# A change to a kernel

A Trainium2 kernel in raw Bass for eight cores. Each change is traced through the code before it is run; then its result is given, and at the end why.

## The inputs

From the reference program:

~~~python
kernel_name = 'mk_seq_preln_d1_jaxref_1024_888129'
def setup_inputs(seed: int = 0):
    np.random.seed(seed)
    _w = jnp.asarray
    def _L0_attn_setup():
        import jax, jax.numpy as jnp
        import numpy as np
        B, N, DIM = (2, 4096, 1024)
        H, DH, F = (16, 64, 256)
        key = jax.random.key(seed)
        ks = jax.random.split(key, 12)
        s = 1.0 / np.sqrt(DIM)
        inp = {'x': jax.random.normal(ks[0], (B, N, DIM), jnp.float32), 'Wq': jax.random.normal(ks[1], (DIM, H * DH), jnp.float32) * s, 'bq': jax.random.normal(ks[2], (H * DH,), jnp.float32) * 0.02, 'Wk': jax.random.normal(ks[3], (DIM, H * DH), jnp.float32) * s, 'bk': jax.random.normal(ks[4], (H * DH,), jnp.float32) * 0.02, 'Wv': jax.random.normal(ks[5], (DIM, H * DH), jnp.float32) * s, 'bv': jax.random.normal(ks[6], (H * DH,), jnp.float32) * 0.02, 'Wproj': jax.random.normal(ks[7], (H * DH, DIM), jnp.float32) * s, 'bproj': jax.random.normal(ks[8], (DIM,), jnp.float32) * 0.02, 'wq_feat': jax.random.normal(ks[9], (DH, F), jnp.float32) / np.sqrt(DH), 'wk_feat': jax.random.normal(ks[10], (DH, F), jnp.float32) / np.sqrt(DH)}
        return inp
    _L0_attn_in = _L0_attn_setup()
    def _L0_ffn_setup():
        import jax, jax.numpy as jnp
        import numpy as np
        D_MODEL = 1024
        D_FF = 4096
        NUM_EXPERTS = 8
        B, N = (16, 1024)
        key = jax.random.key(seed)
        ks = jax.random.split(key, 7)
        s_in = 1.0 / np.sqrt(D_MODEL)
        s_ff = 1.0 / np.sqrt(D_FF)
        return {'x': jax.random.normal(ks[0], (B, N, D_MODEL), dtype=jnp.float32), 'Wr': jax.random.uniform(ks[1], (D_MODEL, NUM_EXPERTS), jnp.float32, -s_in, s_in), 'br': jax.random.uniform(ks[2], (NUM_EXPERTS,), jnp.float32, -s_in, s_in), 'W1': jax.random.uniform(ks[3], (NUM_EXPERTS, D_MODEL, D_FF), jnp.float32, -s_in, s_in), 'b1': jax.random.uniform(ks[4], (NUM_EXPERTS, D_FF), jnp.float32, -s_in, s_in), 'W2': jax.random.uniform(ks[5], (NUM_EXPERTS, D_FF, D_MODEL), jnp.float32, -s_ff, s_ff), 'b2': jax.random.uniform(ks[6], (NUM_EXPERTS, D_MODEL), jnp.float32, -s_ff, s_ff)}
    _L0_ffn_in = _L0_ffn_setup()
    _d = {
        "L0_attn_x": _L0_attn_in["x"],
        "L0_attn_Wq": _L0_attn_in["Wq"],
        "L0_attn_bq": _L0_attn_in["bq"],
        "L0_attn_Wk": _L0_attn_in["Wk"],
        "L0_attn_bk": _L0_attn_in["bk"],
        "L0_attn_Wv": _L0_attn_in["Wv"],
        "L0_attn_bv": _L0_attn_in["bv"],
        "L0_attn_Wproj": _L0_attn_in["Wproj"],
        "L0_attn_bproj": _L0_attn_in["bproj"],
        "L0_attn_wq_feat": _L0_attn_in["wq_feat"],
        "L0_attn_wk_feat": _L0_attn_in["wk_feat"],
        "L0_ffn_Wr": _L0_ffn_in["Wr"],
        "L0_ffn_br": _L0_ffn_in["br"],
        "L0_ffn_W1": _L0_ffn_in["W1"],
        "L0_ffn_b1": _L0_ffn_in["b1"],
        "L0_ffn_W2": _L0_ffn_in["W2"],
        "L0_ffn_b2": _L0_ffn_in["b2"],
    }
    _x0 = _d["L0_attn_x"]
    _d["L0_attn_x"] = jax.random.normal(jax.random.fold_in(jax.random.key(seed), 1), (8, 8192, 1024), dtype=_x0.dtype)
    del _x0
    return _d
~~~

## The kernel

This version passes the check below. Parts that the changes do not touch are left out, as marked.

~~~python
import contextlib
import numpy as np
import ml_dtypes
import concourse.bass as bass
import concourse.mybir as mybir
from concourse.bass_utils import run_bass_kernel_spmd
F32 = mybir.dt.float32
BF16 = mybir.dt.bfloat16
I32 = mybir.dt.int32
AF = mybir.ActivationFunctionType
ALU = mybir.AluOpType
AXX = mybir.AxisListType.X
N_CORES = 8
SEQ = 8192
D = 1024
H = 16
FD = 256
DFF = 4096
NEXP = 8
TG = 512
NG = SEQ // TG
NSUB = SEQ // 128
NU = 8 * NG
TC = 256
NCT = SEQ // TC
LAG_Q = 7
LAG_N = 10
LAG_P = 18
RING = 11
NSLOT = NU + LAG_P + 8
Y_ACT = range(52, 63)
KB = 1024
SMALL0 = 16512
MAIN0 = 20352
MAIN_END = MAIN0 + 204 * KB
# ... lines 36 to 42 left out
def build_program():
    nc = bass.Bass("TRN2", target_bir_lowering=False)
    x_d = nc.dram_tensor("x", [SEQ, D], F32, kind="ExternalInput")
    wq_d = nc.dram_tensor("wq", [D, D], F32, kind="ExternalInput")
    wk_d = nc.dram_tensor("wk", [D, D], F32, kind="ExternalInput")
    wv_d = nc.dram_tensor("wv", [D, D], F32, kind="ExternalInput")
    wp_d = nc.dram_tensor("wp", [D, D], F32, kind="ExternalInput")
    bc_d = nc.dram_tensor("bcols", [128, 16], F32, kind="ExternalInput")
    bvr_d = nc.dram_tensor("bvrep", [128, D], F32, kind="ExternalInput")
    bpr_d = nc.dram_tensor("bprep", [128, D], F32, kind="ExternalInput")
    wqf_d = nc.dram_tensor("wqf", [128, FD], F32, kind="ExternalInput")
    wkf_d = nc.dram_tensor("wkf", [128, FD], F32, kind="ExternalInput")
    wr_d = nc.dram_tensor("wr", [128, 512], F32, kind="ExternalInput")
    rc_d = nc.dram_tensor("rconst", [128, 24], F32, kind="ExternalInput")
    w1_d = nc.dram_tensor("w1", [NEXP * D, DFF], F32, kind="ExternalInput")
    b1_d = nc.dram_tensor("b1", [NEXP * 128, 32], F32, kind="ExternalInput")
    w2_d = nc.dram_tensor("w2", [NEXP * DFF, D], F32, kind="ExternalInput")
    b2_d = nc.dram_tensor("b2", [NEXP, D], F32, kind="ExternalInput")
    eye_d = nc.dram_tensor("eyebf", [128, 128], BF16, kind="ExternalInput")
    eyef_d = nc.dram_tensor("eyef", [128, 128], F32, kind="ExternalInput")
    out_d = nc.dram_tensor("out", [SEQ, D], F32, kind="ExternalOutput")
    x1_scr = nc.dram_tensor("x1scr", [SEQ, D], F32, kind="Internal")
    xn_scr = nc.dram_tensor("xnscr", [NG, 128, 8, TG], BF16, kind="Internal")
    y_scr = nc.dram_tensor("yscr", [SEQ, D], BF16, kind="Internal")
    di_scr = nc.dram_tensor("discr", [2 * NG, 64, 64], F32, kind="Internal")
    ctx = contextlib.ExitStack()
    def at(name, shape, dt, off):
        return nc.alloc_sbuf_tensor_at(name, shape, dt, offset=off)
    small_at = [SMALL0]
    def small(name, shape, dt):
        n = 4 * int(np.prod(shape[1:]))
        t = at(name, shape, dt, small_at[0])
        small_at[0] += (n + 31) // 32 * 32
        assert small_at[0] <= MAIN0
        return t
    def main(name, shape, dt, kb):
        return at(name, shape, dt, MAIN0 + int(kb * KB))
    def sem(name):
        return ctx.enter_context(nc.semaphore(name))
    epscol = small("epscol", [128, 1], F32)
    eyef = small("eyef_s", [128, 128], F32)
    ones128 = small("ones128", [128, 128], F32)
    part = small("part", [128, 1], F32)
    ones32 = small("ones32", [128, 32], BF16)
    rc = small("rconst_s", [128, 24], F32)
# ... lines 88 to 100 left out
    lnv = [small(f"lnv{i}", [128, 4], F32) for i in range(2)]
    rstd = [small(f"rstd{i}", [128, 4], F32) for i in range(2)]
    bsty = small("bsty", [128, 48], F32)
    mvy = small("mvy", [128, 8], F32)
    lnvy = small("lnvy", [128, 4], F32)
    rstdy = small("rstdy", [128, 4], F32)
    nmy = small("nmy", [128, 4], F32)
    nmry = small("nmry", [128, 4], F32)
    wk = main("wk_s", [128, 8, D], BF16, 0)
    wv = main("wv_s", [128, 8, D], BF16, 16)
    wq = main("wq_s", [128, 8, D], BF16, 32)
    wp = main("wp_s", [128, 8, D], BF16, 48)
    xnT = [main(f"xnT{i}", [128, 8, TG], BF16, 64 + 8 * i) for i in range(2)]
    kT = main("kT", [128, 8, TG], BF16, 80)
    v = [main(f"v{i}", [128, 4, H, 65], BF16, 88 + 8.125 * i) for i in range(2)]
    kp = [main(f"kp{i}", [128, 2, 1024], BF16, 104.25 + 4 * i) for i in range(2)]
    ctxacc = main("ctxacc", [65, H * FD], F32, 112.25)
    xa = [main(f"xa{i}", [128, D], F32, 128.25 + 4 * i) for i in range(8)]
    xn = [main(f"xn{i}", [128, 4, D], BF16, 160.25 + 8 * i) for i in range(2)]
    bvrep = main("bvrep_s", [128, D], F32, 176.25)
    dinvb = main("dinvb", [128, 8, TG], F32, 0)
    attT = [main(f"attT{i}", [128, 8, TG], BF16, 16 + 8 * i) for i in range(2)]
    qT = main("qT", [128, 8, TG], BF16, 80)
    xb = [main(f"xb{i}", [128, D], F32, 88 + 4 * i) for i in range(8)]
    wr = main("wr_s", [128, 512], F32, 120)
    qp = [main(f"qp{i}", [128, 2048], BF16, 128.25 + 4 * i) for i in range(RING)]
    y = [main(f"y{i}", [128, D], BF16, 172.25 + 2 * i) for i in range(8)]
    b0 = 188.25
    eye = main("eye", [128, 128], BF16, b0)
    wqf = main("wqf_s", [128, FD], BF16, b0 + 0.25)
    wkf = main("wkf_s", [128, FD], BF16, b0 + 0.75)
    ctxT = main("ctxT", [128, 32, 64], BF16, b0 + 1.25)
    ks = main("ks", [128, 32, 32], BF16, b0 + 5.25)
    bprep = main("bprep_s", [128, D], F32, b0 + 7.25)
    dsb = main("dsb", [128, TG], F32, b0 + 11.25)
    dre = main("dre", [64, 64], F32, b0 + 13.25)
    drr = main("drr", [64, 64], F32, b0 + 13.5)
    w1 = main("w1_s", [128, 8, DFF], BF16, 0)
    ytc = [main(f"ytc{i}", [128, 8, TC], BF16, 64 + 4 * i) for i in range(3)]
    x1c = [main(f"x1c{i}", [128, D], F32, 76 + 4 * i) for i in range(3)]
    b2rep = main("b2rep", [128, D], F32, 88)
# ... lines 142 to 145 left out
    PF = [ctx.enter_context(nc.psum_tensor(f"pf{i}", [128, 1024], F32)) for i in range(2)]
    PK = ctx.enter_context(nc.psum_tensor("pk", [128, 512], F32))
    PV = ctx.enter_context(nc.psum_tensor("pv", [128, 512], F32))
    PC = ctx.enter_context(nc.psum_tensor("pc", [128, 512], F32))
    PT = ctx.enter_context(nc.psum_tensor("pt", [128, 512], F32))
    PTb = [b.bitcast(BF16) for b in (PT[:, :], PC[:, :], PF[1][:, 0:512], PF[1][:, 512:1024])]
    PD = PC[:, :]
    PX = [PV[:, :], PK[:, :]]
# ... lines 154 to 175 left out
    s_xst = [sem(f"s_xst{i}") for i in range(2)]
    s_kmm = sem("s_kmm")
    s_kev = sem("s_kev")
    s_vmm = sem("s_vmm")
    s_vev = sem("s_vev")
    s_kf = sem("s_kf")
    s_kexp = sem("s_kexp")
    s_ctx = sem("s_ctx")
    s_cev = sem("s_cev")
    s_ctf = sem("s_ctf")
    s_cfin = sem("s_cfin")
    s_xnl = [sem(f"s_xnl{i}") for i in range(2)]
    s_qmm = sem("s_qmm")
    s_qev = sem("s_qev")
    s_qf = sem("s_qf")
    s_qexp = sem("s_qexp")
    s_dmm = sem("s_dmm")
    s_dadd = sem("s_dadd")
    s_dre = sem("s_dre")
    s_drc = sem("s_drc")
    s_dist = sem("s_dist")
    s_dbc = [sem(f"s_dbc{i}") for i in range(2)]
    s_n = sem("s_n")
    s_att = sem("s_att")
    s_pr = sem("s_pr")
    s_xb = [sem(f"s_xb{i}") for i in range(8)]
    s_xbp = sem("s_xbp")
    s_x1 = sem("s_x1")
    s_x1st = [sem(f"s_x1st{i}") for i in range(8)]
    s_vy = sem("s_vy")
    s_rstdy = sem("s_rstdy")
    s_yd = sem("s_y_dve")
    s_ya = sem("s_y_act")
    s_nmr = sem("s_nmr")
    s_ysm = sem("s_ysm")
    s_wr = sem("s_wr")
    s_yst = [sem(f"s_yst{i}") for i in range(8)]
    s_rdve = sem("s_router_dve")
    s_rpe = sem("s_router_pe")
    s_idx = sem("s_idx")
    s_gb1 = sem("s_gb1")
    s_gb2 = sem("s_gb2")
# ... lines 218 to 226 left out
    N_CONST = 3
    def wait_y(eng, n):
        if n in Y_ACT:
            eng.wait_ge(s_ya, n - Y_ACT[0] + 1)
        elif n < Y_ACT[0]:
            eng.wait_ge(s_yd, n + 1)
        else:
            eng.wait_ge(s_yd, n + 1 - len(Y_ACT))
    def sp_prog(sp):
        def load_xa(n):
            if n >= 8:
                sp.wait_ge(s_aff, n - 7)
            sp.dma_start(out=xa[n % 8][:, :], in_=x_d[n * 128:(n + 1) * 128, :]
                         ).then_inc(s_xa[n % 8], 16)
        def load_xn(g):
            sp.wait_ge(s_xst[g % 2], 16 * (NG // 2))
            if g < 2:
                sp.wait_ge(s_vmm, 8 * (NG - 1 + g))
            else:
                sp.wait_ge(s_qmm, 8 * (g - 1))
            sp.dma_start(out=xnT[g % 2][:, :, :], in_=xn_scr[g]).then_inc(s_xnl[g % 2], 16)
        sp.dma_start(out=eye[:, :], in_=eye_d[:, :]).then_inc(s_eye, 16)
        for n in range(4):
            load_xa(n)
        sp.dma_start(out=bcols[:, :], in_=bc_d[:, :]).then_inc(s_bc, 16)
        sp.wait_ge(s_wk[1], 16)
        sp.dma_start(out=bvrep[:, :], in_=bvr_d[:, :]).then_inc(s_bv, 16)
# ... lines 254 to 258 left out
        sp.dma_start(out=bprep[:, :], in_=bpr_d[:, :]).then_inc(s_const, 16)
        sp.dma_start(out=eyef[:, :], in_=eyef_d[:, :]).then_inc(s_const, 16)
        sp.dma_start(out=rc[:, :], in_=rc_d[:, :]).then_inc(s_const, 16)
        for g in range(NG):
            if 4 <= g + 2 < NG:
                for s in range(4):
                    load_xa(4 * (g + 2) + s)
            if g < 2:
                sp.wait_ge(s_tev, 8 * (g + 1))
            else:
                for s in range(4):
                    sp.wait_ge(s_aff, 4 * g + s + 1)
                    if s == 0:
                        sp.wait_ge(s_kmm, 8 * (g - 1))
                        sp.wait_ge(s_vmm, 8 * (g - 1))
                        sp.wait_ge(s_xst[g % 2], 16 * (g // 2))
                    sp.dma_start_transpose(out=xnT[g % 2][:, :, s * 128:(s + 1) * 128],
                                           in_=xn[g % 2][:, s, :]).then_inc(s_xtr[g % 2], 16)
                sp.wait_ge(s_xtr[g % 2], 64 * (g // 2))
            sp.dma_start(out=xn_scr[g], in_=xnT[g % 2][:, :, :]).then_inc(s_xst[g % 2], 16)
        load_xn(0)
        load_xn(1)
        for u in range(NSLOT + 1):
            if u % 8 == 1 and 2 <= (u + 15) // 8 < NG:
                load_xn((u + 15) // 8)
            if u % 2 == 1 and 0 <= (u - LAG_P + 8) // 2 < NSUB:
                n = (u - LAG_P + 8) // 2
                if n < 8:
                    sp.wait_ge(s_cfin, 8)
                else:
                    wait_y(sp, n - 8)
                    sp.wait_ge(s_x1st[n % 8], 16 * (n // 8))
                sp.dma_start(out=xb[n % 8][:, :], in_=x_d[n * 128:(n + 1) * 128, :]
                             ).then_inc(s_xb[n % 8], 16)
            if u % 2 == 1 and 0 <= (u - LAG_P - 2) // 2 < NSUB:
                n = (u - LAG_P - 2) // 2
                sp.wait_ge(s_x1, 2 * n + 2)
                sp.dma_start(out=x1_scr[n * 128:(n + 1) * 128, :], in_=xb[n % 8][:, :]
                             ).then_inc(s_x1st[n % 8], 16)
            w = u - LAG_P - 6
            if w >= 0 and w % 4 < 2 and w // 4 < NSUB // 2:
                n = 2 * (w // 4) + w % 4
                wait_y(sp, n)
                sp.dma_start(out=y_scr[n * 128:(n + 1) * 128, :], in_=y[n % 8][:, :]
                             ).then_inc(s_yst[n % 8], 16)
            if u == 3:
                sp.wait_ge(s_cfin, 8)
                sp.dma_start(out=wr[:, :], in_=wr_d[:, :]).then_inc(s_wr, 16)
            if u in (NU + 9, NU + 11, NU + 13):
                if u == NU + 9:
                    sp.wait_ge(s_qmm, NU)
                    sp.wait_ge(s_qf, 2 * NU)
                load_yt(sp, (u - NU - 9) // 2)
        sp.wait_ge(s_gw1[2], 16)
        for n in range(3):
            load_x1(sp, n)
        for t in range(NCT):
# ... lines 316 to 318 left out
            for n in (2 * t, 2 * t + 1):
                sp.wait_ge(s_oc, 2 * n + 2)
                sp.dma_start(out=out_d[n * 128:(n + 1) * 128, :], in_=x1c[n % 3][:, :]
                             ).then_inc(s_ost[n % 3], 16)
                if n + 3 < NSUB:
                    sp.wait_ge(s_ost[n % 3], 16 * (n // 3 + 1))
                    load_x1(sp, n + 3)
        for i in range(3):
            sp.wait_ge(s_ost[i], 16 * len(range(i, NSUB, 3)))
    def load_yt(sp, t):
        for n in (2 * t, 2 * t + 1):
            sp.wait_ge(s_yst[n % 8], 16 * (n // 8 + 1))
        sp.dma_start_transpose(out=ytc[t % 3][:, :, :], in_=y_scr[t * TC:(t + 1) * TC, :]
                               ).then_inc(s_ytc[t % 3], 16)
    def load_x1(sp, n):
        sp.wait_ge(s_x1st[n % 8], 16 * (n // 8 + 1))
        sp.dma_start(out=x1c[n % 3][:, :], in_=x1_scr[n * 128:(n + 1) * 128, :]
                     ).then_inc(s_x1c[n % 3], 16)
    def act_prog(act):
        n_ln = [0]
        def rstd_of(s_var, n_var, var, ln, out, s_out):
            act.wait_ge(s_var, n_var)
            act.activation(ln, var, AF.Ln, bias=epscol[:, :], scale=1.0).then_inc(s_ln, 1)
            n_ln[0] += 1
            act.wait_ge(s_ln, n_ln[0])
            act.activation(out, ln, AF.Exp, bias=0.0, scale=-0.5).then_inc(s_out, 1)
        def rstd_0(s):
            rstd_of(s_va, s + 1, mv[0][:, 2 * s + 1:2 * s + 2], lnv[0][:, s:s + 1],
                    rstd[0][:, s:s + 1],
                    s_rstd)
        def rstd_a(g):
            rstd_of(s_va, 4 * (g + 1), mv[g % 2][:, 1:8:2], lnv[g % 2][:, 0:4],
                    rstd[g % 2][:, 0:4], s_rstd)
        def rstd_y(j):
            s = 2 * (j % 2)
            rstd_of(s_vy, 2 * (j + 1), mvy[:, 2 * s + 1:2 * s + 4:2], lnvy[:, s:s + 2],
                    rstdy[:, s:s + 2], s_rstdy)
        def apply_y(n):
            s = n % 4
            c = 2 * (n - Y_ACT[0])
            act.activation(nmy[:, s:s + 1], mvy[:, 2 * s:2 * s + 1], AF.Copy, bias=0.0,
                           scale=-1.0).then_inc(s_nmr, 1)
            act.wait_ge(s_rstdy, n // 2 + 1)
            act.wait_ge(s_nmr, c + 1)
            act.activation(nmry[:, s:s + 1], nmy[:, s:s + 1], AF.Identity, bias=0.0,
                           scale=rstdy[:, s:s + 1]).then_inc(s_nmr, 1)
            act.wait_ge(s_nmr, c + 2)
            act.wait_ge(s_ysm, (n - 8) // 2 + 1)
            act.wait_ge(s_yst[n % 8], 16 * (n // 8))
            act.activation(y[n % 8][:, :], xb[n % 8][:, :], AF.Identity,
                           bias=nmry[:, s:s + 1], scale=rstdy[:, s:s + 1]).then_inc(s_ya, 1)
        def d_regroup(hf):
            act.wait_ge(s_dadd, hf + 1)
            if hf >= 1:
                act.wait_ge(s_drc, hf)
            act.dma_start(out=dre[:, :],
                          in_=dsb[0:128:16, :].rearrange("h (a b) -> h a b", b=64)
                          ).then_inc(s_dre, 16)
        def d_store(hf):
            act.wait_ge(s_drc, hf + 1)
            act.dma_start(out=di_scr[hf], in_=drr[:, :]).then_inc(s_dist, 16)
        def d_spread(hf):
            h0 = 4 * (hf % 2)
            act.wait_ge(s_dist, 16 * (hf + 1))
            if hf == 0:
                act.wait_ge(s_kmm, NU)
            if hf >= 2:
                act.wait_ge(s_att, 4 * (hf - 1))
            for par in range(2):
                act.dma_start(out=dinvb[64 * par:64 * par + 64, h0:h0 + 4, :],
                              in_=di_scr[hf, 32 * par:32 * par + 32, :]
                              .rearrange("(c a) b -> c (a b)", a=8).partition_broadcast(64)
                              ).then_inc(s_dbc[hf % 2], 16)
        def t_ev(g, p):
            n, s, half = 8 * g + p, p // 2, p % 2
            act.wait_ge(s_tp, n + 1)
            act.activation(xnT[g][:, 4 * half:4 * half + 4, s * 128:(s + 1) * 128],
                           PTb[n % 4][:, 0:512].rearrange("p (c t) -> p c t", t=128),
                           AF.Copy).then_inc(s_tev, 1)
        def k_ev(g, p):
            act.wait_ge(s_kmm, 8 * g + p + 1)
            act.activation(kT[:, p, :], PK[:, :], AF.Identity, bias=bkc[:, p:p + 1], scale=1.0
                           ).then_inc(s_kev, 1)
        def k_exp(g, p):
            n = 8 * g + p
            for par in range(2):
                act.wait_ge(s_kf, 2 * n + par + 1)
                if par == 0 and n >= 2:
                    act.wait_ge(s_ctx, n - 1)
                act.activation(kp[p % 2][:, par, :], PF[par][:, :], AF.Exp).then_inc(s_kexp, 1)
        def q_ev(n):
            act.wait_ge(s_qmm, n + 1)
            act.activation(qT[:, n % 8, :], PX[(n - LAG_Q) % 2] if n >= LAG_Q else PK[:, :], AF.Identity,
                           bias=bqc[:, n % 8:n % 8 + 1], scale=1.0).then_inc(s_qev, 1)
        def q_exp(u, fc):
            act.wait_ge(s_qf, 2 * u + fc + 1)
            if fc == 0 and u >= RING:
                act.wait_ge(s_n, u - RING + 1)
            act.activation(qp[u % RING][:, fc * 1024:(fc + 1) * 1024], PF[fc][:, :], AF.Exp
                           ).then_inc(s_qexp, 1)
# ... lines 419 to 428 left out
        for p in range(8):
            t_ev(1, p)
        for g in range(NG):
            for p in range(8):
                if g == 0 and p == 1:
                    rstd_a(2)
                k_exp(g, p)
                if g + 1 < NG:
                    k_ev(g + 1, p)
                elif p >= 1:
                    if p == 1:
                        act.wait_ge(s_const, 16 * N_CONST)
                    q_ev(p - 1)
                if p == 4 and g + 3 < NG:
                    rstd_a(g + 3)
        for u in range(NSLOT + 1):
            if u + LAG_Q < NU:
                q_ev(u + LAG_Q)
            if u < NU:
                q_exp(u, 0)
                q_exp(u, 1)
            if u % 4 == 0 and 4 <= u <= NU:
                d_regroup(u // 4 - 1)
            if u % 4 == 1 and 5 <= u <= NU + 1:
                d_store((u - 5) // 4)
            if u % 4 == 2 and 6 <= u <= NU + 2:
                d_spread((u - 6) // 4)
            w = u - LAG_P - 4
            if w >= 0 and w % 4 == 0 and w < NU:
                rstd_y(w // 4)
                for n in (w // 2, w // 2 + 1):
                    if n in Y_ACT:
                        apply_y(n)
        act.wait_ge(s_gb1, 16)
        for n, (t, fc) in enumerate(F1_ORDER):
            act.wait_ge(s_f1, n + 1)
            act.activation(hb[t % 3][:, fc, :], P1[n % 4], AF.Relu, bias=b1selT[:, fc:fc + 1],
                           scale=1.0).then_inc(s_hev, 1)
    def dve_prog(dve):
        n_d = [0]
        def mark(ins):
            n_d[0] += 1
            ins.then_inc(s_d, 1)
            return n_d[0]
        def stats_a(g, s):
            n = 4 * g + s
            dve.wait_ge(s_xa[n % 8], 16 * (n // 8 + 1))
            b = 12 * s
            dve.bn_stats(bst[:, b:b + 6], xa[n % 8][:, 0:512])
            c = mark(dve.bn_stats(bst[:, b + 6:b + 12], xa[n % 8][:, 512:1024]))
            dve.wait_ge(s_d, c)
            dve.bn_aggr(mv[g % 2][:, 2 * s:2 * s + 2],
                        bst[:, b:b + 12].rearrange("p (a b) -> p a b", b=6)
                        ).then_inc(s_va, 1)
        def apply_a(g, s):
            n = 4 * g + s
            if g == 0:
                dve.wait_ge(s_rstd, s + 1)
            elif s == 0:
                dve.wait_ge(s_rstd, g + 4)
            if g in (2, 3):
                dve.wait_ge(s_tp, 8 * (g - 2) + 2 * s + 2)
            elif g >= 4 and s == 0:
                dve.wait_ge(s_xtr[g % 2], 64 * (g // 2 - 1))
            dve.tensor_scalar(xn[g % 2][:, s, :], xa[n % 8][:, :],
                              mv[g % 2][:, 2 * s:2 * s + 1], rstd[g % 2][:, s:s + 1], ALU.subtract, ALU.mult).then_inc(s_aff, 1)
        def c_acc(g, p):
            dst = ctxacc[:, p * 512:(p + 1) * 512]
            dve.wait_ge(s_ctx, 8 * g + p + 1)
            if g == 0:
                dve.tensor_copy(dst, PC[0:65, :]).then_inc(s_cev, 1)
            else:
                dve.wait_ge(s_cev, 8 * (g - 1) + p + 1)
                dve.tensor_tensor(dst, PC[0:65, :], dst, ALU.add).then_inc(s_cev, 1)
        def v_ev(g, p):
            s, half = p % 4, p // 4
            if g == 0 and p == 0:
                dve.wait_ge(s_bv, 16)
            dve.wait_ge(s_vmm, 8 * g + p + 1)
            dve.tensor_tensor(v[g % 2][:, s, half * 8:half * 8 + 8, 0:64],
                              PV[:, :].rearrange("p (a b) -> p a b", b=64),
                              bvrep[:, half * 512:half * 512 + 512]
                              .rearrange("p (a b) -> p a b", b=64), ALU.add).then_inc(s_vev, 1)
        def c_fin(p):
            pv = PT[:, 0:260].rearrange("p (a b) -> p a b", b=65)
            dve.wait_ge(s_ctf, p + 1)
            dve.tensor_copy(ctxT[:, 4 * p:4 * p + 4, :], pv[:, :, 0:64])
            dve.tensor_copy(ks[:, 4 * p:4 * p + 4, 16 * (p % 2)], pv[:, :, 64]).then_inc(s_cfin, 1)
        def att(n):
            g, p = n // 8, n % 8
            dve.wait_ge(s_n, n + 1)
            if p % 4 == 0:
                dve.wait_ge(s_dbc[p // 4], 32 * (g + 1))
                if p == 0 and g >= 2:
                    dve.wait_ge(s_pr, 8 * (g - 1))
            dve.tensor_tensor(attT[g % 2][:, p, :], PX[(n + LAG_N) % 2], dinvb[:, p, :], ALU.mult
                              ).then_inc(s_att, 1)
        def d_add(hf):
            dve.wait_ge(s_dmm, hf + 1)
            if hf >= 1:
                dve.wait_ge(s_dre, 16 * hf)
            dve.tensor_scalar(dsb[:, :], PD, 1e-6, None, ALU.add).then_inc(s_dadd, 1)
        def d_rec(hf):
            dve.wait_ge(s_dre, 16 * (hf + 1))
            if hf >= 1:
                dve.wait_ge(s_dist, 16 * hf)
            dve.reciprocal(drr[:, :], dre[:, :]).then_inc(s_drc, 1)
        def x1_ev(w):
            n, half = w // 2, w % 2
            dve.wait_ge(s_pr, w + 1)
            if half == 0:
                dve.wait_ge(s_xbp, n + 1)
            dst = xb[n % 8][:, half * 512:half * 512 + 512]
            dve.tensor_tensor(dst, PX[(w + LAG_P + 1) % 2], dst, ALU.add).then_inc(s_x1, 1)
        def stats_y(w):
            n, half = w // 2, w % 2
            s = n % 4
            b = 12 * s
            dve.wait_ge(s_x1, w + 1)
            c = mark(dve.bn_stats(bsty[:, b + 6 * half:b + 6 * half + 6],
                                  xb[n % 8][:, half * 512:half * 512 + 512]))
            if half == 1:
                dve.wait_ge(s_d, c)
                dve.bn_aggr(mvy[:, 2 * s:2 * s + 2],
                            bsty[:, b:b + 12].rearrange("p (a b) -> p a b", b=6)
                            ).then_inc(s_vy, 1)
        def apply_y(n):
            s = n % 4
            dve.wait_ge(s_rstdy, n // 2 + 1)
            if n >= 8:
                dve.wait_ge(s_ysm, (n - 8) // 2 + 1)
                dve.wait_ge(s_yst[n % 8], 16 * (n // 8))
            dve.tensor_scalar(y[n % 8][:, :], xb[n % 8][:, :], mvy[:, 2 * s:2 * s + 1],
                              rstdy[:, s:s + 1], ALU.subtract, ALU.mult).then_inc(s_yd, 1)
        dve.memset(epscol[:, :], 1e-5).then_inc(s_ms, 1)
        for i in range(2):
# ... lines 565 to 577 left out
        for p in range(8):
            v_ev(0, p)
            if p >= 4:
                stats_a(2, p - 4)
        for g in range(NG):
            for p in range(8):
                if p > 0:
                    c_acc(g, p - 1)
                elif g > 0:
                    c_acc(g - 1, 7)
                if g + 1 < NG:
                    v_ev(g + 1, p)
                if g == 0 and 1 <= p < 5:
                    apply_a(2, p - 1)
                if g + 3 < NG:
                    if p < 4:
                        stats_a(g + 3, p)
                    else:
                        apply_a(g + 3, p - 4)
                if g == NG - 1 and p >= 2:
                    if p == 2:
                        dve.wait_ge(s_ms, 5)
                    c_fin(p - 2)
        for u in range(NSLOT + 1):
            if u == 0:
                c_acc(NG - 1, 7)
                c_fin(6)
            if u == 1:
                c_fin(7)
            if u % 4 == 1 and 5 <= u <= NU + 1:
                d_add((u - 5) // 4)
            if u % 4 == 2 and 6 <= u <= NU + 2:
                d_rec((u - 6) // 4)
            if 0 <= u - LAG_N < NU:
                att(u - LAG_N)
            if 0 <= u - LAG_P < NU:
                x1_ev(u - LAG_P)
                stats_y(u - LAG_P)
            w = u - LAG_P - 5
            if w >= 0 and w % 4 < 2 and w // 4 < NSUB // 2:
                n = 2 * (w // 4) + w % 4
                if n not in Y_ACT:
                    apply_y(n)
        dve.wait_ge(s_wr, 16)
        dve.wait_ge(s_ysm, NSUB // 2)
        c = mark(dve.scalar_tensor_tensor(dsb[:, :], PT[:, :], 1.0, wr[:, :], ALU.mult,
                                          ALU.mult, accum_out=part[:, :]))
        dve.wait_ge(s_d, c)
        dve.tensor_scalar(rsum[:, :], rc[:, 16:24], part[:, :], None, ALU.mult
                          ).then_inc(s_rdve, 1)
        dve.wait_ge(s_rpe, 1)
        c = mark(dve.scalar_tensor_tensor(score[:, :], PK[:, 0:8], 1.0 / SEQ, rc[:, 0:8],
                                          ALU.mult, ALU.add))
        dve.wait_ge(s_d, c)
        c = mark(dve.reduce_max(smax[:, :], score[:, :], axis=AXX))
        dve.wait_ge(s_d, c)
        c = mark(dve.tensor_scalar(cand[:, :], score[:, :], smax[:, :], -8.0, ALU.is_ge,
                                   ALU.mult))
        dve.wait_ge(s_d, c)
        c = mark(dve.tensor_tensor(cand2[:, :], cand[:, :], rc[:, 8:16], ALU.add))
        dve.wait_ge(s_d, c)
        dve.tensor_reduce(esel[:, :], cand2[:, :], AXX, ALU.min).then_inc(s_rdve, 1)
        dve.wait_ge(s_gb2, 16)
        for n in range(NSUB):
            xt = x1c[n % 3]
            dve.wait_ge(s_x1c[n % 3], 16 * (n // 3 + 1))
# ... lines 644 to 649 left out
    def pe_prog(pe):
        def t_a(g, p):
            n, s, half = 8 * g + p, p // 2, p % 2
            if half == 0:
                pe.wait_ge(s_aff, 4 * g + s + 1)
            if n >= 4:
                pe.wait_ge(s_tev, n - 3)
            for c in range(4):
                c0 = (4 * half + c) * 128
                i_t = pe.transpose(PTb[n % 4][:, c * 128:(c + 1) * 128],
                                   xn[g % 2][:, s, c0:c0 + 128], eye[:, :])
            i_t.then_inc(s_tp, 1)
        def k_proj(g, p):
            if p == 0 and g < 2:
                pe.wait_ge(s_tev, 8 * (g + 1))
            elif p == 0:
                pe.wait_ge(s_xtr[g % 2], 64 * (g // 2))
            if 8 * g + p >= 1:
                pe.wait_ge(s_kev, 8 * g + p)
            if g == 0 and p % 4 == 0:
                pe.wait_ge(s_wk[p // 4], 16)
            for dc in range(8):
                i_k = pe.matmul(PK[:, :], wk[:, dc, p * 128:(p + 1) * 128],
                                xnT[g % 2][:, dc, :], start=(dc == 0), stop=(dc == 7))
            i_k.then_inc(s_kmm, 1)
        def v_proj(g, p):
            s, half = p % 4, p // 4
            if g == 0 and s == 0:
                pe.wait_ge(s_wv[half], 16)
            if 8 * g + p >= 1:
                pe.wait_ge(s_vev, 8 * g + p)
            for dc in range(8):
                i_v = pe.matmul(PV[:, :], xnT[g % 2][:, dc, s * 128:(s + 1) * 128],
                                wv[:, dc, half * 512:half * 512 + 512],
                                start=(dc == 0), stop=(dc == 7))
            i_v.then_inc(s_vmm, 1)
        def k_feat(g, p):
            n = 8 * g + p
            pe.wait_ge(s_kev, n + 1)
            if n >= 1:
                pe.wait_ge(s_kexp, 2 * n)
            for s in range(4):
                for par in range(2):
                    i_f = pe.matmul(PF[par][:, s * 256:(s + 1) * 256],
                                    kT[64 * par:64 * par + 64, p, s * 128:(s + 1) * 128],
                                    wkf[64 * par:64 * par + 64, :], start=True, stop=True)
                    if s == 3:
                        i_f.then_inc(s_kf, 1)
        def k_ctx(g, p):
# ... lines 699 to 702 left out
            if n >= 1:
                pe.wait_ge(s_cev, n)
            for par in range(2):
                for s in range(4):
                    i_c = pe.matmul(PC[0:65, par * 256:(par + 1) * 256],
                                    v[g % 2][:, s, 2 * p + par, :],
                                    kp[p % 2][:, par, s * 256:(s + 1) * 256],
                                    start=(s == 0), stop=(s == 3))
            i_c.then_inc(s_ctx, 1)
        def ctx_t(p):
            pe.wait_ge(s_cev, 8 * (NG - 1) + p + 1)
            if p >= 1:
                pe.wait_ge(s_cfin, p)
            for i in range(4):
                c0 = p * 512 + i * 128
                i_t = pe.transpose(PT[:, i * 65:(i + 1) * 65], ctxacc[:, c0:c0 + 128],
                                   eyef[0:65, 0:65])
            i_t.then_inc(s_ctf, 1)
        def q_proj(n):
# ... lines 722 to 724 left out
            if n == 0:
                pe.wait_ge(s_wq, 16)
                pe.wait_ge(s_kev, NU)
            elif u < 0:
                pe.wait_ge(s_qev, n)
            elif u == 0:
                pe.wait_ge(s_vev, NU)
            elif u < LAG_N:
                pe.wait_ge(s_qev, n - 1)
            else:
                pe.wait_ge(s_att, u - LAG_N + 1)
            for dc in range(8):
                i_q = pe.matmul(PX[u % 2] if u >= 0 else PK[:, :],
                                wq[:, dc, p * 128:(p + 1) * 128],
                                xnT[g % 2][:, dc, :], start=(dc == 0), stop=(dc == 7))
            i_q.then_inc(s_qmm, 1)
        def q_feat(u):
            pe.wait_ge(s_qev, u + 1)
            for fc in range(2):
                if u >= 1:
                    pe.wait_ge(s_qexp, 2 * u - 1 + fc)
                elif fc == 0:
                    pe.wait_ge(s_kexp, 2 * NU)
                for par in range(2):
                    i_f = pe.matmul(PF[fc][:, par * 512:(par + 1) * 512],
                                    wqf[64 * par:64 * par + 64, fc * 128:(fc + 1) * 128],
                                    qT[64 * par:64 * par + 64, u % 8, :], start=True, stop=True)
                i_f.then_inc(s_qf, 1)
        def num(n):
            p, u = n % 8, n + LAG_N
            if n == 0:
                pe.wait_ge(s_cfin, 8)
            if u > LAG_P:
                pe.wait_ge(s_x1, u - LAG_P)
            else:
                pe.wait_ge(s_qev, u + LAG_Q - 1)
            pe.wait_ge(s_qexp, 2 * n + 2)
            for fc in range(2):
                for par in range(2):
                    c0 = fc * 1024 + par * 512
                    i_n = pe.matmul(PX[u % 2][64 * par:64 * par + 64, :],
                                    ctxT[:, 4 * p + 2 * par + fc, :],
                                    qp[n % RING][:, c0:c0 + 512], start=(fc == 0),
                                    stop=(fc == 1))
            i_n.then_inc(s_n, 1)
        def den(hf):
            if hf == 0:
                pe.wait_ge(s_cfin, 8)
            else:
                pe.wait_ge(s_dadd, hf)
            pe.wait_ge(s_qexp, 8 * (hf + 1))
            for k in range(2):
                for fc in range(2):
                    for j in range(4):
                        pair, par = 4 * hf + 2 * (j % 2) + k, j // 2
                        c0 = fc * 1024 + par * 512
                        i_d = pe.matmul(PD[32 * j:32 * j + 32, :],
                                        ks[:, 4 * (pair % 8) + 2 * par + fc, :],
                                        qp[pair % RING][:, c0:c0 + 512],
                                        start=(k == 0 and fc == 0),
                                        stop=(k == 1 and fc == 1))
            i_d.then_inc(s_dmm, 1)
        def proj(w):
            g, s, half, u = w // 8, (w % 8) // 2, w % 2, w + LAG_P
            if w % 8 == 0:
                pe.wait_ge(s_att, 8 * (g + 1))
            if w == 0:
                pe.wait_ge(s_wp, 16)
            if u - 1 + LAG_Q < NU:
                pe.wait_ge(s_qev, u + LAG_Q)
            elif u - 1 - LAG_N < NU:
                pe.wait_ge(s_att, u - LAG_N)
            else:
                pe.wait_ge(s_x1, w - 1)
            for dc in range(8):
                i_p = pe.matmul(PX[(u + 1) % 2], attT[g % 2][:, dc, s * 128:(s + 1) * 128],
                                wp[:, dc, half * 512:half * 512 + 512],
                                start=(dc == 0), stop=(dc == 7))
            i_p.then_inc(s_pr, 1)
        def y_sum(j):
            wait_y(pe, 2 * j)
            wait_y(pe, 2 * j + 1)
            if j == 0:
                pe.wait_ge(s_ms, 6)
            for half in range(2):
                for k in range(2):
                    r0 = 32 * (half + 2 * k)
                    i_s = pe.matmul(PT[r0:r0 + 32, :], ones32[:, :],
                                    y[(2 * j + k) % 8][:, half * 512:half * 512 + 512],
                                    start=(j == 0), stop=(j == NSUB // 2 - 1))
            i_s.then_inc(s_ysm, 1)
        pe.wait_ge(s_eye, 16)
# ... lines 817 to 825 left out
        pe.wait_ge(s_ms, 3)
        for g in range(NG):
            for p in range(8):
                k_feat(g, p)
                if g + 1 < NG:
                    k_proj(g + 1, p)
                elif p >= 1:
# ... lines 833 to 835 left out
                elif g > 0:
                    k_ctx(g - 1, 7)
                if g + 1 < NG:
                    v_proj(g + 1, p)
                if g == NG - 1 and p >= 2:
                    if p == 2:
                        pe.wait_ge(s_const, 16 * N_CONST)
                    ctx_t(p - 2)
        pe.wait_ge(s_wqf, 16)
        for u in range(NSLOT):
            if 0 <= u - LAG_N < NU:
                num(u - LAG_N)
            if 0 <= u - LAG_P < NU:
                proj(u - LAG_P)
            if u + LAG_Q < NU:
                q_proj(u + LAG_Q)
            if u == 0:
                k_ctx(NG - 1, 7)
                ctx_t(6)
            if u == 1:
                ctx_t(7)
            if u < NU:
                q_feat(u)
            if u % 4 == 0 and 4 <= u <= NU:
                den(u // 4 - 1)
            w = u - LAG_P - 7
            if w >= 0 and w % 4 == 0 and w // 4 < NSUB // 2:
                y_sum(w // 4)
        pe.wait_ge(s_rdve, 1)
        pe.matmul(PK[:, 0:8], ones128[:, :], rsum[:, :], start=True, stop=True
                  ).then_inc(s_rpe, 1)
        def f1(t, fc):
            n = F1_POS[(t, fc)]
            if n >= 4:
                pe.wait_ge(s_hev, n - 3)
            for dc in range(8):
                i_f = pe.matmul(P1[n % 4], w1[:, dc, fc * 128:(fc + 1) * 128],
                                ytc[t % 3][:, dc, :], start=(dc == 0), stop=(dc == 7))
            i_f.then_inc(s_f1, 1)
        def f2(t, k, fc0, fc1):
            st, half = k // 2, k % 2
            for fc in range(fc0, fc1):
                i_f = pe.matmul(P2[k], hb[t % 3][:, fc, st * 128:(st + 1) * 128],
                                w2[fc][:, half * 512:half * 512 + 512],
                                start=(fc == 0), stop=(fc == 31))
            if fc1 == 32:
                i_f.then_inc(s_f2, 1)
# ... lines 883 to 889 left out
        for t in range(NCT):
            pe.wait_ge(s_hev, F1_DONE[t])
            if t == 0:
                for q, (f0, f1e) in enumerate(W2_BLOCKS):
                    pe.wait_ge(s_gw2[q], 16)
                    for k in range(4):
                        f2(0, k, f0, f1e)
            else:
                for k in range(4):
                    pe.wait_ge(s_oc, 4 * (t - 1) + k + 1)
# ... lines 900 to 903 left out
                    f1(t + 3, fc)
    def pool_prog(pool):
        pool.wait_ge(s_xa[1], 16)
        for i in range(2):
            pool.dma_start(out=wk[:, :, i * 512:(i + 1) * 512],
                           in_=wk_d.rearrange("(dc p) c -> p dc c", p=128)
                           [:, :, i * 512:(i + 1) * 512]).then_inc(s_wk[i], 16)
        pool.dma_start(out=wkf[:, :], in_=wkf_d[:, :]).then_inc(s_wkf, 16)
        for i in range(2):
            pool.dma_start(out=wv[:, :, i * 512:(i + 1) * 512],
                           in_=wv_d.rearrange("(dc p) c -> p dc c", p=128)
                           [:, :, i * 512:(i + 1) * 512]).then_inc(s_wv[i], 16)
        pool.dma_start(out=wqf[:, :], in_=wqf_d[:, :]).then_inc(s_wqf, 16)
        pool.wait_ge(s_kmm, 32)
        pool.dma_start(out=wq[:, :, :], in_=wq_d.rearrange("(dc p) c -> p dc c", p=128)
                       ).then_inc(s_wq, 16)
        pool.wait_ge(s_kmm, 48)
        pool.dma_start(out=wp[:, :, :], in_=wp_d.rearrange("(dc p) c -> p dc c", p=128)
                       ).then_inc(s_wp, 16)
        pool.wait_ge(s_const, 16 * N_CONST)
        for n in range(NSUB):
            pool.wait_ge(s_xb[n % 8], 16 * (n // 8 + 1))
            pool.tensor_tensor(xb[n % 8][:, :], xb[n % 8][:, :], bprep[:, :], ALU.add
                               ).then_inc(s_xbp, 1)
        pool.wait_ge(s_rdve, 2)
        pool.tensor_copy(eseli[:, :], esel[:, :]).then_inc(s_idx, 1)
        pool.wait_ge(s_idx, 1)
        e = pool.value_load(eseli[0:1, 0:1])
        pool.dma_start(out=b1selT[:, :],
                       in_=b1_d.rearrange("(e p) f -> p e f", p=128)[:, bass.ds(e, 1), :]
                       ).then_inc(s_gb1, 16)
        w1_src = w1_d.rearrange("(k p) f -> p k f", p=128)
        w2_src = w2_d.rearrange("(k p) c -> p k c", p=128)
        for b, (c0, cw) in enumerate(W1_BLOCKS):
            pool.dma_start(out=w1[:, :, c0:c0 + cw],
                           in_=w1_src[:, bass.ds(e * 8, 8), c0:c0 + cw]
                           ).then_inc(s_gw1[b], 16)
        for i in range(8):
            pool.wait_ge(s_x1st[i], 16 * (NSUB // 8))
        pool.dma_start(out=b2rep[:, :],
                       in_=b2_d[bass.ds(e, 1), :].partition_broadcast(128)
                       ).then_inc(s_gb2, 16)
        for i in range(8):
            pool.wait_ge(s_yst[i], 16 * (NSUB // 8))
        for q, (f0, f1e) in enumerate(W2_BLOCKS):
            dst = w2a[:, f0:f1e, :] if f1e <= 18 else w2b[:, f0 - 18:f1e - 18, :]
            pool.dma_start(out=dst, in_=w2_src[:, bass.ds(e * 32 + f0, f1e - f0), :]
                           ).then_inc(s_gw2[q], 16)
    with nc.Block() as block:
# ... lines 953 to 959 left out
_NC_CACHE = {}
def _get_nc():
    if "nc" not in _NC_CACHE:
        _NC_CACHE["nc"] = build_program()
    return _NC_CACHE["nc"]
# ... lines 965 to 969 left out
    def c(a):
        return np.ascontiguousarray(np.asarray(a, dtype=f32))
    def rows(a):
        return np.ascontiguousarray(np.broadcast_to(c(a).reshape(1, -1), (128, a.size)))
# ... lines 974 to 1007 left out
def kernel(**inputs):
    nc = _get_nc()
    in_maps = _stage_inputs(**inputs)
    res = run_bass_kernel_spmd(nc, in_maps, core_ids=list(range(N_CORES)))
    out = np.stack([np.asarray(r["out"], dtype=np.float32) for r in res.results], axis=0)
    return out
~~~

## The check

Each version is built for the chip and then run in the instruction-level simulator with its race detector on. The run must end, and the outputs must be finite and agree with the reference within bounds. A version can fail by a data race, a semaphore race, a deadlock, NaN or inf, wrong values, a read of memory that it has not written, or a refusal by the build. The simulator fills memory that was never written with NaN and refuses most reads of bytes that still belong to an earlier tile.

## Change 1, to the kernel above

~~~diff
--- before.py
+++ after.py
@@ -64,7 +64,6 @@
     x1_scr = nc.dram_tensor("x1scr", [SEQ, D], F32, kind="Internal")
     xn_scr = nc.dram_tensor("xnscr", [NG, 128, 8, TG], BF16, kind="Internal")
     y_scr = nc.dram_tensor("yscr", [SEQ, D], BF16, kind="Internal")
-    di_scr = nc.dram_tensor("discr", [2 * NG, 64, 64], F32, kind="Internal")
     ctx = contextlib.ExitStack()
     def at(name, shape, dt, off):
         return nc.alloc_sbuf_tensor_at(name, shape, dt, offset=off)
@@ -118,7 +117,8 @@
     xa = [main(f"xa{i}", [128, D], F32, 128.25 + 4 * i) for i in range(8)]
     xn = [main(f"xn{i}", [128, 4, D], BF16, 160.25 + 8 * i) for i in range(2)]
     bvrep = main("bvrep_s", [128, D], F32, 176.25)
-    dinvb = main("dinvb", [128, 8, TG], F32, 0)
+    dinvb = [main(f"dinvb{i}", [128, TG], F32, 2 * i) for i in range(4)]
+    drow = main("drow", [128, 4 * TG], F32, 8)
     attT = [main(f"attT{i}", [128, 8, TG], BF16, 16 + 8 * i) for i in range(2)]
     qT = main("qT", [128, 8, TG], BF16, 80)
     xb = [main(f"xb{i}", [128, D], F32, 88 + 4 * i) for i in range(8)]
@@ -193,8 +193,9 @@
     s_dadd = sem("s_dadd")
     s_dre = sem("s_dre")
     s_drc = sem("s_drc")
-    s_dist = sem("s_dist")
-    s_dbc = [sem(f"s_dbc{i}") for i in range(2)]
+    s_drow = sem("s_drow")
+    s_shf = sem("s_shf")
+    s_drz = sem("s_drz")
     s_n = sem("s_n")
     s_att = sem("s_att")
     s_pr = sem("s_pr")
@@ -285,12 +286,13 @@
                 n = (u - LAG_P + 8) // 2
                 if n < 8:
                     sp.wait_ge(s_cfin, 8)
+                    sp.wait_ge(s_qf, 2 * (u - 2))
                 else:
                     wait_y(sp, n - 8)
                     sp.wait_ge(s_x1st[n % 8], 16 * (n // 8))
                 sp.dma_start(out=xb[n % 8][:, :], in_=x_d[n * 128:(n + 1) * 128, :]
                              ).then_inc(s_xb[n % 8], 16)
-            if u % 2 == 1 and 0 <= (u - LAG_P - 2) // 2 < NSUB:
+            if u % 2 == 0 and 0 <= (u - LAG_P - 2) // 2 < NSUB:
                 n = (u - LAG_P - 2) // 2
                 sp.wait_ge(s_x1, 2 * n + 2)
                 sp.dma_start(out=x1_scr[n * 128:(n + 1) * 128, :], in_=xb[n % 8][:, :]
@@ -374,21 +376,15 @@
             act.dma_start(out=dre[:, :],
                           in_=dsb[0:128:16, :].rearrange("h (a b) -> h a b", b=64)
                           ).then_inc(s_dre, 16)
-        def d_store(hf):
+        def d_back(hf):
             act.wait_ge(s_drc, hf + 1)
-            act.dma_start(out=di_scr[hf], in_=drr[:, :]).then_inc(s_dist, 16)
-        def d_spread(hf):
-            h0 = 4 * (hf % 2)
-            act.wait_ge(s_dist, 16 * (hf + 1))
             if hf == 0:
-                act.wait_ge(s_kmm, NU)
-            if hf >= 2:
-                act.wait_ge(s_att, 4 * (hf - 1))
-            for par in range(2):
-                act.dma_start(out=dinvb[64 * par:64 * par + 64, h0:h0 + 4, :],
-                              in_=di_scr[hf, 32 * par:32 * par + 32, :]
-                              .rearrange("(c a) b -> c (a b)", a=8).partition_broadcast(64)
-                              ).then_inc(s_dbc[hf % 2], 16)
+                act.wait_ge(s_drz, 1)
+            else:
+                act.wait_ge(s_shf, 4 * hf)
+            for r0 in (0, 32):
+                act.dma_start(out=drow[r0:128:64, :].rearrange("p (a b) -> p a b", b=64),
+                              in_=drr[:, :]).then_inc(s_drow, 16)
         def t_ev(g, p):
             n, s, half = 8 * g + p, p // 2, p % 2
             act.wait_ge(s_tp, n + 1)
@@ -449,10 +445,8 @@
                 q_exp(u, 1)
             if u % 4 == 0 and 4 <= u <= NU:
                 d_regroup(u // 4 - 1)
-            if u % 4 == 1 and 5 <= u <= NU + 1:
-                d_store((u - 5) // 4)
             if u % 4 == 2 and 6 <= u <= NU + 2:
-                d_spread((u - 6) // 4)
+                d_back((u - 6) // 4)
             w = u - LAG_P - 4
             if w >= 0 and w % 4 == 0 and w < NU:
                 rstd_y(w // 4)
@@ -517,12 +511,17 @@
         def att(n):
             g, p = n // 8, n % 8
             dve.wait_ge(s_n, n + 1)
-            if p % 4 == 0:
-                dve.wait_ge(s_dbc[p // 4], 32 * (g + 1))
-                if p == 0 and g >= 2:
-                    dve.wait_ge(s_pr, 8 * (g - 1))
-            dve.tensor_tensor(attT[g % 2][:, p, :], PX[(n + LAG_N) % 2], dinvb[:, p, :], ALU.mult
+            dve.wait_ge(s_shf, n + 1)
+            if p == 0 and g >= 2:
+                dve.wait_ge(s_pr, 8 * (g - 1))
+            dve.tensor_tensor(attT[g % 2][:, p, :], PX[(n + LAG_N) % 2], dinvb[n % 4][:, :], ALU.mult
                               ).then_inc(s_att, 1)
+        def spread(n):
+            dve.wait_ge(s_drow, 32 * (n // 4 + 1))
+            if n >= 4:
+                dve.wait_ge(s_att, n - 3)
+            dve.stream_shuffle(dinvb[n % 4][:, :], drow[:, (n % 4) * TG:(n % 4 + 1) * TG],
+                               [0] * 32).then_inc(s_shf, 1)
         def d_add(hf):
             dve.wait_ge(s_dmm, hf + 1)
             if hf >= 1:
@@ -531,7 +530,7 @@
         def d_rec(hf):
             dve.wait_ge(s_dre, 16 * (hf + 1))
             if hf >= 1:
-                dve.wait_ge(s_dist, 16 * hf)
+                dve.wait_ge(s_drow, 32 * hf)
             dve.reciprocal(drr[:, :], dre[:, :]).then_inc(s_drc, 1)
         def x1_ev(w):
             n, half = w // 2, w % 2
@@ -606,18 +605,20 @@
                 c_fin(7)
             if u % 4 == 1 and 5 <= u <= NU + 1:
                 d_add((u - 5) // 4)
-            if u % 4 == 2 and 6 <= u <= NU + 2:
-                d_rec((u - 6) // 4)
             if 0 <= u - LAG_N < NU:
                 att(u - LAG_N)
             if 0 <= u - LAG_P < NU:
                 x1_ev(u - LAG_P)
                 stats_y(u - LAG_P)
+            if 0 <= u - LAG_N + 1 < NU:
+                spread(u - LAG_N + 1)
             w = u - LAG_P - 5
             if w >= 0 and w % 4 < 2 and w // 4 < NSUB // 2:
                 n = 2 * (w // 4) + w % 4
                 if n not in Y_ACT:
                     apply_y(n)
+            if u % 4 == 2 and 6 <= u <= NU + 2:
+                d_rec((u - 6) // 4)
         dve.wait_ge(s_wr, 16)
         dve.wait_ge(s_ysm, NSUB // 2)
         c = mark(dve.scalar_tensor_tensor(dsb[:, :], PT[:, :], 1.0, wr[:, :], ALU.mult,
@@ -921,6 +922,8 @@
         pool.dma_start(out=wp[:, :, :], in_=wp_d.rearrange("(dc p) c -> p dc c", p=128)
                        ).then_inc(s_wp, 16)
         pool.wait_ge(s_const, 16 * N_CONST)
+        pool.wait_ge(s_kmm, NU)
+        pool.memset(drow[:, :], 1.0).then_inc(s_drz, 1)
         for n in range(NSUB):
             pool.wait_ge(s_xb[n % 8], 16 * (n // 8 + 1))
             pool.tensor_tensor(xb[n % 8][:, :], xb[n % 8][:, :], bprep[:, :], ALU.add
~~~

### Trace

1. Hunks in order.
- `di_scr` (DRAM) goes.
- `dinvb` becomes four `[128, 512]` F32 tiles at 0, 2, 4, 6 KB. `drow` `[128, 2048]` F32 is added at 8 KB.
- `s_dist` and `s_dbc` go; `s_drow`, `s_shf`, `s_drz` come.
- SP: xb loads with n < 8 also wait for `s_qf`. The x1 store moves from odd to even u.
- ACT: `d_store` and `d_spread` are replaced by `d_back` at u % 4 == 2.
- DVE: `att` waits for `s_shf` and reads `dinvb[n % 4]`. `spread(n)` is new, at slot n + 9. `d_rec` waits for `s_drow` and moves to the end of its slot.
- Pool: `wait_ge(s_kmm, NU)` and a memset of `drow` come before the bprep adds.

2. Space. `dinvb` covers 0–8 KB. `drow` is 2048 × 4 = 8192 bytes, so it covers 8–16 KB, and `attT[0]` starts at 16. The old tenant is `wk` at 0–16 KB, last read by `k_proj(15,7)`, the 128th `s_kmm`. The memset waits for NU = 128. `d_back(0)` waits for `s_drz`, and `spread(0)` waits for `s_drow` 32, so every new write follows the last `wk` read. The later tenant `w1` is loaded after `s_rdve` 2, which DVE gives after its whole slot loop.

3. Data layout. Do the right rows arrive? `den` puts pair offset 2(j%2)+k, parity j//2, in row 32j+16k. Regroup row r = 2j+k is then 4·par + pair offset, spread over 8 partitions of `dre`. Partitions 0–31 of `drr` are therefore parity 0, and 32–63 are parity 1. `drow[0:128:64]` takes 2 rows of 32×64, so row 0 gets parity 0 and row 64 parity 1. The second DMA fills rows 32 and 96 alike. Shuffling with `[0] * 32` copies each 32-partition block's first row, giving parity 0 on partitions 0–63 and parity 1 on 64–127. Columns `(n % 4) * TG` select pair n % 4. This matches what `dinvb[:, p, :]` held. Both SBUF sides change partition in dim 0 only, as the Trainium skill's DMA page demands.

4. Unwritten bytes. The shuffle reads all 128 partitions of `drow`, while the DMAs write four. The memset with 1.0 fills the rest and precedes `d_back(0)` by `s_drz`.

5. Reuse and counts.
- `s_drow` rises by 32 per hf. The next pair of DMAs follows `d_rec(hf+1)`, which waits for `32 * (hf+1)`, so two groups never share the count.
- `drr` is rewritten only after that same wait.
- `drow` is rewritten after `act.wait_ge(s_shf, 4 * hf)`, which means shuffles 0..4hf−1 are done.
- `dinvb[n % 4]` is rewritten after `s_att` ≥ n−3, so `att(n-4)` is done.
- `att(n)` reads after `s_shf` ≥ n+1.

No race appears in these.

6. SP changes. The n = 0 load is at u = 11 and waits for `s_qf` 18, i.e. `q_feat(8)`. The n = 7 load is at u = 25 and waits for 46, i.e. `q_feat(22)`. PE slot 22 begins with `num(12)`, which needs `s_x1` 4; that needs xb tiles 0 and 1, loaded at u = 11 and 13. No cycle there. The x1 store of n is at u = 20 + 2n and waits for `s_x1` 2n+2, from DVE slot 2n+19. The last is n = 63 at u = 146, inside `range(NSLOT + 1)` = 155. The reload into the same tile comes at 2n+27, after the store. This closes too.

7. The new ACT wait could hold ACT back. `d_back(hf)` sits at ACT slot u = 4hf+6 and needs `spread(4hf-1)`, which DVE reaches at slot 4hf+8 = u+2. Does anything before that point need ACT to go on past `d_back`? First trip, hf = 1, u = 10: it needs `spread(3)` at DVE slot 12, after `att(2)`, which needs `num(2)`. `num(2)` waits for `s_qev` 18, and `q_ev(17)` is issued in ACT slot 10 ahead of `d_back`. `q_feat(11)` needs `s_qexp` 21 and 22, and `q_exp(10, ...)` is ahead as well. DVE slots 11 and 12 contain no `apply_y`, since w = u−23 is negative. The first trip passes with a stall.

8. hf = 2 and 3 (u = 14 and 18) end at DVE slots 16 and 20, where w is still negative. For hf = 3, `proj(1)` at PE slot 19 needs `s_qev` 26, and `q_ev(25)` is ahead in ACT slot 18. These pass too.

9. Middle trip, hf = 4, u = 22. The ACT body is in this order: `q_ev(29)`, `q_exp(22, ...)`, then `d_back(4)`, then `w = u - LAG_P - 4` = 0, so `rstd_y(0)`. `d_back(4)` executes `act.wait_ge(s_shf, 16)`, which needs `spread(15)`. The call is `spread(u - LAG_N + 1)`, so n = 15 belongs to DVE slot 24.

10. On DVE, slot 23 runs `att(13)`, `x1_ev(5)`, `stats_y(5)`, `spread(14)` (bringing `s_shf` to 15), and then `w = u - LAG_P - 5` = 0. Here n = 0, which is not in `Y_ACT` (52–62), so `apply_y(0)` runs `dve.wait_ge(s_rstdy, n // 2 + 1)` = 1. The first increment of `s_rstdy` comes from `rstd_y(0)`, in ACT slot 22 after `d_back(4)`. Slot 24 of DVE lies behind this wait.

11. Is there another way out? `s_shf` is raised only by `spread`, in DVE order, and stands at 15. `s_rstdy` is raised only through `rstd_y`. Each engine runs its own stream in order, so a wait at its head stops what follows. The cycle is closed: ACT waits for DVE slot 24, while DVE slot 23 waits for ACT's `rstd_y(0)`. The old `d_spread(4)` waited for `s_att` 12, i.e. `att(11)` at DVE slot 21, before `apply_y(0)`, so it had no such cycle.

12. Remaining place: the Pool waits for `s_kmm` 128 and `s_const` do not depend on Pool's xb work, so they end. The omitted parts of `act_prog` lie before the slot loop and do not alter the order inside it.

13. Weighing: layout, initialisation and buffer reuse hold. The one fault is the ACT/DVE cycle at hf = 4, which arises on every schedule because it depends only on program order. The forecast is a hang around slot 22–23.

Verdict before the run: it deadlocks (chance of passing: 3 in 100).

### Result

The version deadlocked.

~~~text
DeadlockException: Deadlock detected!
simulate(): machine quiescent with 5 timeline(s) still parked — deadlock:
  Core 0: PE waits for ACT, ACT waits for DVE, DVE waits for PE.
  Core 0: PE is stuck at I-14799 (EventSemaphore, just before kernel.py:801): s_qev (Sem145) is 26 and must be >= 27. ACT I-2588 (Activation, kernel.py:407) would add 1, but comes 4 instructions after I-2584, where ACT is stuck; 101 more instructions would add to it.
  Core 0: ACT is stuck at I-2584 (EventSemaphore, just before kernel.py:386): s_shf (Sem153) is 11 and must be >= 12. DVE I-6988 (StreamShuffle, kernel.py:523) would add 1, but comes 7 instructions after I-6981, where DVE is stuck; 116 more instructions would add to it.
  Core 0: DVE is stuck at I-6981 (EventSemaphore, just before kernel.py:541): s_pr (Sem157) is 2 and must be >= 3. PE I-14807 (Matmult, kernel.py:801) would add 1, but comes 8 instructions after I-14799, where PE is stuck; 125 more instructions would add to it.
  Core 0: PL is stuck at I-32559 (EventSemaphore, just before kernel.py:929): s_xb6 (Sem164) is 0 and must be >= 16. SP I-511 (DMACopy, kernel.py:293) would add 16, but comes 4 instructions after I-507, where SP is stuck; 7 more instructions would add to it.
  Core 0: SP is stuck at I-507 (EventSemaphore, just before kernel.py:298): s_x1 (Sem167) is 2 and must be >= 4. DVE I-6983 (TensorTensor, kernel.py:541) would add 1, but comes 2 instructions after I-6981, where DVE is stuck; 125 more instructions would add to it.
~~~

## Trying a fix

ACT is held in `d_back(3)`, slot 18: `s_shf` is 11 and needs 12 from `spread(11)`, DVE slot 20. There DVE first meets `x1_ev(2)`, whose `s_pr` is 2 and needs 3 from `proj(2)`. PE holds `proj(2)` at `s_qev` 26, needing 27 from `q_ev(26)`, ACT slot 19. Step 8 missed this chain; step 9's cycle comes one trip later. The change's `d_back` call in slot 4hf+6 sets it off, since `spread(4hf-1)` runs in slot 4hf+8. The Pool and SP waits only follow. A repair must issue `d_back(hf)` late enough for that shuffle, yet before `spread(4hf)` in slot 4hf+9. ACT slot 4hf+8 meets both and keeps the wait that protects `drow`; shifting shuffles earlier would need more `dinvb` buffers.

~~~diff
--- before.py
+++ after.py
@@ -446,6 +446,6 @@
             if u % 4 == 0 and 4 <= u <= NU:
                 d_regroup(u // 4 - 1)
-            if u % 4 == 2 and 6 <= u <= NU + 2:
-                d_back((u - 6) // 4)
+            if u % 4 == 0 and 8 <= u <= NU + 4:
+                d_back((u - 8) // 4)
             w = u - LAG_P - 4
             if w >= 0 and w % 4 == 0 and w < NU:
~~~

In slot 4hf+8, `q_ev` for the next `proj` and every `rstd_y` that DVE meets before `spread(4hf-1)` have already been issued, so both cycles close. `d_regroup(hf+1)` ahead of it waits for `d_add` at the start of DVE slot 4hf+9, before `spread(4hf)`. `d_rec(hf+1)` still follows `d_back(hf)`. All 32 trips remain, the last at u = 132. The remaining risk is a fault in late slots or final values that the hang hid. Chance of passing: 88 in 100.

The patched version passed the check.

The pass confirms that the slot 4hf+8 call ends the hang in the simulator; it was not run on a chip. The patch cures the fault, adds no wait and keeps the change, but gives up two ACT slots of lead before `spread(4hf)`. The first cause says "would need more `dinvb` buffers". That is false for one slot: `spread(n)` in slot n+8 needs `att(n-4)` from slot n+6, so four suffice. The words "A repair must issue `d_back(hf)` late enough" are therefore too strict: with the shuffles one slot earlier, `spread(11)` would stand in DVE slot 19, before `x1_ev(2)`, and `spread(15)` in slot 23 ahead of `apply_y(0)`. That repair was not run. No other printed place needs mending.

## Why change 1 failed

A wait is safe only if no instruction ahead of its increment depends on something queued behind the wait. This follows from the in-order engine streams and the printed counts. Before the change, two halves of `dinvb` let `d_spread(hf)` wait for `att(4hf-5)`, DVE slot 4hf+5, before its own slot. A chip would hang too: the Trainium skill's hang page lists an unsatisfiable set of semaphore waits as a cause.

The trace in hindsight. The verdict was right, but the ring reported is not the one the trace named. Steps 7 and 9 to 11 found the guilty wait, yet placed the stop at hf = 4.

Step 8 is false: "These pass too". That holds for hf = 2, whose trip ends at DVE slot 16 before any `x1_ev`, but not for hf = 3. It tested `proj(1)` at slot 19 and missed `proj(2)` at slot 20, whose result `x1_ev(2)` awaits ahead of `spread(11)`.

Step 13 is false: "The one fault is the ACT/DVE cycle at hf = 4" and "around slot 22–23". The stop is one trip earlier.

The hf = 4 cycle through `apply_y(0)` follows from the code but was not reached. The patched version lacks it: `d_back(4)` stands in ACT slot 24, behind `rstd_y(0)` in slot 22.

To carry over. When a change makes one engine wait for a later slot of another in a software pipeline, list every wait that the other engine meets before that increment, then every wait of the third engine that feeds it, at each trip where a new stage such as `proj` or `apply_y` starts.
